# A change to a kernel

A Trainium2 kernel in Tile. Each change is traced through the code before it is run; then its result is given, and at the end why.

## The inputs

From the reference program:

~~~python
kernel_name = 'mk_gnn_preln_d2_gnn_r8_8c6726'
~~~

The reference program's inputs, by name, type and shape:

~~~text
x: float32 [6250, 128]
src: int32 [106250]
dst: int32 [106250]
L0_gnn_W: float32 [128, 128]
L0_gnn_b: float32 [128]
L1_gnn_Wq: float32 [128, 128]
L1_gnn_bq: float32 [128]
L1_gnn_Wk: float32 [128, 128]
L1_gnn_bk: float32 [128]
L1_gnn_Wv: float32 [128, 128]
L1_gnn_bv: float32 [128]
L1_gnn_gamma: float32 [128]
L1_gnn_beta: float32 [128]
~~~

## The kernel

This version passes the check below. Parts that the changes do not touch are left out, as marked.

~~~python
from contextlib import ExitStack
import concourse.bass as bass
import concourse.tile as tile
from concourse import mybir
from concourse._compat import with_exitstack
F32 = mybir.dt.float32
F16 = mybir.dt.float16
BF16 = mybir.dt.bfloat16
I32 = mybir.dt.int32
U16 = mybir.dt.uint16
U32 = mybir.dt.uint32
AF = mybir.ActivationFunctionType
# ... lines 13 to 16 left out
DVE = mybir.EngineType.DVE
PE = mybir.EngineType.PE
ACT = mybir.EngineType.Activation
# ... lines 20 to 29 left out
J = CELLS + FAR
# ... lines 31 to 36 left out
CN = 5
# ... lines 38 to 42 left out
CE = 3
# ... lines 44 to 48 left out
class Kernel:
# ... lines 50 to 57 left out
        self.NB = -(-self.N // P)
# ... lines 59 to 76 left out
    def setup(self, early):
        self.early = early
        nc, tc, ctx, NB, N = self.nc, self.tc, self.ctx, self.NB, self.N
        self.const = const = self.const_pool
        self.nodes = self.early.enter_context(tc.tile_pool(name="nodes", bufs=1))
        self.rows_of_l0 = self.early.enter_context(tc.tile_pool(name="gathered", bufs=5))
# ... lines 83 to 92 left out
        self.first_c = early.enter_context(ExitStack())
        self.hp = hp = self.first_c.enter_context(tc.tile_pool(name="head", bufs=1))
# ... lines 95 to 118 left out
        self.before = const.tile([P, P], F16, name="before")
        nc.vector.tensor_scalar(self.before, diff, 0.0, None, op0=OP.is_gt)
# ... lines 121 to 144 left out
        self.slot_f = const.tile([P, P], F32, name="slots")
# ... lines 146 to 171 left out
    def head(self):
        nc, tc, const, NB, NP, N, ER = self.nc, self.tc, self.const, self.NB, self.NP, self.N, self.ER
# ... lines 174 to 181 left out
        with self.first_c:
            hp = self.hp
            hw = self.first_c.enter_context(tc.tile_pool(name="headw", bufs=2))
            ps = self.first_c.enter_context(tc.tile_pool(name="headps", bufs=2, space=PSUM))
# ... lines 186 to 224 left out
            at = hp.tile([P, SEG, ENDS + 1], F32, name="at")
# ... lines 226 to 323 left out
    def starts(self, hp, ps, degs):
        nc, NB, n = self.nc, self.NB, PC + 1
# ... lines 326 to 337 left out
        at = hp.tile([P, n], F32, name="starts")
# ... lines 339 to 349 left out
        for k, first in enumerate((0, CN, n * P)):
            for a in range(CQ):
                nc.sync.dma_start(w[a * CW:(a + 1) * CW, k, :],
                                  bass.AP(tensor=o.tensor, offset=o.offset + first + a * P,
# ... lines 354 to 368 left out
    def layer0(self):
        nc, tc, NB, NP, N, E, EC, ER, ET = self.nc, self.tc, self.NB, self.NP, self.N, self.E, self.EC, self.ER, self.ET
# ... lines 371 to 387 left out
        with ExitStack() as l0c:
            l0k = l0c.enter_context(tc.tile_pool(name="l0k", bufs=1))
            l0 = l0c.enter_context(tc.tile_pool(name="l0", bufs=2))
            fin = l0c.enter_context(tc.tile_pool(name="fin", bufs=3))
            finps = l0c.enter_context(tc.tile_pool(name="finps", bufs=2, space=PSUM))
            l0ps = l0c.enter_context(tc.tile_pool(name="l0ps", bufs=2, space=PSUM))
            perm = l0c.enter_context(tc.tile_pool(name="perm", bufs=1, space=PSUM))
            cbps = l0c.enter_context(tc.tile_pool(name="cbps", bufs=2, space=PSUM))
# ... lines 396 to 451 left out
            def keys():
                s_i, d_i = self.rows["src"][:, :ER], self.rows["dst"][:, :ER]
                own = l0.tile([P, ER], F16, name="own16", tag="h16", bufs=2)
                nc.vector.tensor_tensor(own, d_i, s_i, op=OP.is_equal)
                nc.vector.scalar_tensor_tensor(own, own, 1.0, self.end, op0=OP.mult, op1=OP.mult,
# ... lines 457 to 459 left out
                r["from"] = l0k.tile([P, P], I32, name="from")
# ... lines 461 to 469 left out
                nc.vector.tensor_tensor(past, past, own, op=OP.add)
# ... lines 471 to 476 left out
                nc.vector.scalar_tensor_tensor(pair16, own, 64.0, t, op0=OP.mult, op1=OP.add)
# ... lines 478 to 681 left out
                lane = l0.tile([P, P], F16, name="win_lane", bufs=2)
                nc.scalar.copy(lane[:, :m], pt[:, P:P + m])
                let_go(k)
                wins[q] = [code, lane]
            counted, since = [], []
            def count_pair(b, j):
                q, m = b // CQ, CQ * CW
                code, lane = wins[q]
                w0 = b % CQ * CW + 2 * j
                oh = l0.tile([P, 2, 256], F16, name="wide", bufs=WIDE)
                ols = []
                for h in range(2):
                    w = w0 + h
                    if w % PT == 0:
                        n = min(PT, m - w)
                        wins["ol"] = l0.tile([P, P, PT], F16, name="win_ol", bufs=2)
                        nc.vector.tensor_tensor(wins["ol"][:, :, :n], self.lanes[:, :, :n],
                                                lane[:, None, w:w + n].to_broadcast([P, P, n]), op=OP.is_equal)
                    nc.vector.tensor_scalar(oh[:, h, :CN * NB], self.slot16[:, :CN * NB], code[:, w:w + 1], None,
                                            op0=OP.is_equal)
                    ols.append(wins["ol"][:, :, w % PT])
                counted.append((j, oh, ols))
                if len(counted) > CP:
                    put_counts()
            def put_counts():
                j, oh, ols = counted.pop(0)
                cb = cbps.tile([P, 512], F32, name="cb")
                since.append(j)
                for h in range(2):
                    nc.tensor.matmul(cb[:, h * CN * NB:(h + 1) * CN * NB], ols[h], oh[:, h, :CN * NB], start=True,
                                     stop=True)
                c0 = 2 * j * CN
                nc.scalar.copy(self.counts[:, c0:c0 + 2 * CN, :].rearrange("p n b -> p (n b)"), cb[:, :2 * CN * NB])
            prods, done, due = {}, {}, []
            def product(b, b0, b1):
                if b0 == 0:
                    load0(b)
                    prods[b] = cbps.tile([P, 512], F32, name="cb")
                for k in range(b0, b1):
                    for x in range(3):
                        nc.tensor.matmul(prods[b][:, :D], self.counts[:, :P, k], self.xwp[:, k, x, :],
                                         start=(k, x) == (0, 0), stop=(k, x) == (NB - 1, 2))
                if b1 == NB:
                    done[b] = prods.pop(b)
                    since.clear()
                    due.append(b)
            def take_products():
                while due:
                    b = due.pop(0)
                    own = loads[b][0]
                    nc.vector.tensor_add(own, own, done.pop(b)[:, :P])
                    chains.append([0, finish0(b)])
            todo = [(10, keys, 0)]
            todo += [(1.2, lambda b=b: counts(b, 1), 0) for b in range(NB + 1)] + [(1, offsets, 1)]
            todo += [(4, lambda i=i: rank(i), 0) for i in range((NB + 1) // 2)]
            todo.append((15, positions, 0))
            n0 = sum(c for c, _, _ in todo)
            todo += [(0.38, lambda t=t: place(t), 0) for t in range(EC)]
            todo += [(0.3, put, 0)] * LAG + [(6, unpack, 0)]
            for table, what, cols in ((lrow, "loc", NB * J), (drow, "rel", NB * CELLS)):
                todo += [(0.7, lambda a=(table, what, c, m): rows_of(a[0], r[a[1]], *a[2:]), 1)
                         for c, m in groups(cols, P)]
            todo.append((4, flags, 1))
            def pairs(b):
                return [(0.6, lambda j=j: count_pair(b, j), 0) for j in range(CW // 2)]
            def products(b):
                return [(0.5, lambda k=k, n=n: product(b, k, k + n), 0) for k, n in groups(NB, 9)]
            more = [(0.1, lambda: ask_windows(0), 0), (0.7, lambda: turn_windows(0), 1), (0.1, lambda: keep_windows(0), 0)]
            for b in range(PC):
                these = pairs(b)
                if b:
                    these[CP:CP] = products(b - 1)
                if b % CQ == CQ - 1 and b + 1 < PC:
                    q = (b + 1) // CQ
                    these.insert(2, (0.1, lambda q=q: ask_windows(q), 0))
                    these.insert(-6, (0.7, lambda q=q: turn_windows(q), 1))
                    these.insert(-3, (0.1, lambda q=q: keep_windows(q), 0))
                more += these
            more += [(0.2, put_counts, 0)] * CP + products(PC - 1)
            steps = self.NG0 - GA
# ... lines 762 to 768 stand in the diff
                stuck = []
                while True:
                    behind = [l for l in lists if l[0] and l[2] < l[1](k) and l not in stuck]
                    if not behind:
                        return
                    for l in behind:
                        c, f, wants = l[0][0]
                        if wants and not free() or l[0] is more and done and since:
                            stuck.append(l)
                            continue
                        l[0].pop(0)
                        l[2] += c
                        f()
            def advance():
                before = 99
                for c in chains[:]:
                    if c[0] + 2 <= before:
                        moved = next(c[1], 0)
                        if moved == 0:
                            chains.remove(c)
                            continue
                        c[0] += moved == 1
                    before = c[0]
            loads = {}
            def load0(b):
                own = fin.tile([P, D], F32, name="own", bufs=4)
                nc.sync.dma_start(own, gtab_v[:, b, :])
                xs = fin.tile([P, 1, D], F32, name="xs0", bufs=4)
                if b < NB - 1:
                    nc.sync.dma_start(xs[:, 0, :], self.x[b * P:(b + 1) * P, :])
                else:
                    nc.vector.memset(xs, 0.0)
                    nc.sync.dma_start(xs[:self.LAST, 0, :], self.x[b * P:N, :])
                loads[b] = own, xs
            def finish0(b):
                own, xs = loads.pop(b)
                if b >= PC:
                    if b + 1 < NB:
                        load0(b + 1)
                    mine = fin.tile([P, P], F32, name="mine")
                    nc.vector.tensor_copy(mine, acc[:, b * P - NODE0:(b + 1) * P - NODE0])
                    yield 1
                    while not free():
                        yield 2
                    po, k = bank()
                    nc.tensor.transpose(po[:, :P], mine, self.ident)
                    yield 1
                    nc.vector.tensor_add(own, own, po[:, :P])
                    let_go(k)
                nc.vector.scalar_tensor_tensor(own, own, self.dinv[:, b:b + 1], self.b0_r, op0=OP.mult, op1=OP.add)
                nc.vector.scalar_tensor_tensor(xs[:, 0, :], own, 0.0, xs[:, 0, :], op0=OP.max, op1=OP.add)
                nc.sync.dma_start(xtab_v[:, b, :], xs[:, 0, :])
                st = fin.tile([P, nc.vector.BN_STATS_DIM], F32, name="bn_st")
                mv = fin.tile([P, nc.vector.BN_AGGR_DIM], F32, name="bn_mv")
                nc.vector.bn_stats(st, xs[:, 0, :])
                nc.vector.bn_aggr(mv, st)
                rs = fin.tile([P, 1], F32, name="rs")
                nc.scalar.activation(rs, mv[:, 1:2], AF.Sqrt, bias=self.eps0)
                yield 1
                nc.vector.reciprocal(rs, rs)
                nm = fin.tile([P, 1], F32, name="nm")
                nc.vector.scalar_tensor_tensor(nm, mv[:, 0:1], -1.0, rs, op0=OP.mult, op1=OP.mult)
                hs = fin.tile([P, D], F32, name="hs")
                nc.scalar.activation(hs, xs[:, 0, :], AF.Relu, bias=nm, scale=rs)
                nc.sync.dma_start(htab_v[:, b, :], hs)
                yield 1
                while not free():
                    yield 2
                pw, k = bank()
                nc.tensor.transpose(pw[:, :P], hs, self.ident)
                hT = fin.tile([P, P], F32, name="hT")
                nc.scalar.copy(hT, pw[:, :P])
                yield 1
                nc.tensor.matmul(pw[:, P:4 * P], hT, self.wT.rearrange("p a b -> p (a b)"), start=True, stop=False)
                nc.tensor.matmul(pw[:, P:4 * P], self.onesb, self.biasp, start=False, stop=True)
                qkv = fin.tile([P, 3 * D], F32, name="kvout", bufs=2)
                nc.scalar.copy(qkv, pw[:, P:4 * P])
                let_go(k)
                q, kv = qkv[:, :D], qkv[:, D:]
                nc.sync.dma_start(kvtab_v[:, b, :], kv)
# ... lines 849 to 876 left out
            def add(g):
                c = (g - GA) // 8
                if (g - GA) % 8 == 0:
                    k = min(8, self.NG0 - g)
                    _, ats[c] = nc.values_load_multi_w_load_instructions(
                        to_i[0:1, g:g + k], engines=[DVE], min_val=0, max_val=NP - NODE0,
# ... lines 883 to 888 left out
            with ExitStack():
# ... lines 890 to 906 left out
                while chains or todo:
                    advance()
                    beside(2 * steps)
            assert not todo and not more and not blocks
    def layer1(self):
        nc, tc, NB = self.nc, self.tc, self.NB
# ... lines 913 to 918 left out
        with ExitStack() as l1c:
            l1k = l1c.enter_context(tc.tile_pool(name="l1k", bufs=1))
# ... lines 921 to 923 left out
            l1 = l1c.enter_context(tc.tile_pool(name="l1", bufs=2))
            pqp = l1c.enter_context(tc.tile_pool(name="pqp", bufs=3, space=PSUM))
            kvps = l1c.enter_context(tc.tile_pool(name="kvps", bufs=2, space=PSUM))
            ohps = l1c.enter_context(tc.tile_pool(name="ohps", bufs=2, space=PSUM))
            pop = l1c.enter_context(tc.tile_pool(name="pop", bufs=1, space=PSUM))
            identb, pid = self.identb, self.pid
            po2 = pop.tile([P, 2, 256], F32, name="po2")
            steps = [list(range(c, c + n)) for c, n in groups(J, G1)]
            near = [s for s in steps if s[-1] < CELLS]
            far = [s for s in steps if s[-1] >= CELLS]
            steps = []
            while far or near:
                if far:
                    steps.append(far.pop(0))
                if near:
                    steps.append(near.pop(0))
            units = [(b, k) for b in range(NB) for k in range(len(steps))]
# ... lines 941 to 951 left out
            def fetch(b, k):
# ... lines 953 to 955 left out
                tiles = steps[k]
# ... lines 957 to 975 left out
                        for i in range(c, c + w):
                            mine = [(h, x) for h in range(2) if 2 * tiles[i] + h < PB for x in range(3)]
                            for h, x in mine:
                                nc.tensor.matmul(pk[:, i - c, :], ohD[:, h, i * P:(i + 1) * P],
                                                 kvp[:, 2 * tiles[i] + h, x, :], start=(h, x) == mine[0],
                                                 stop=(h, x) == mine[-1])
                        nc.scalar.copy(kv[:, c:c + w, :], pk[:, :w, :])
                pq = pqp.tile([P, 512], F32, name="pq")
                for i in range(n):
                    left = ohT[:, i * P:(i + 1) * P]
                    for x in range(3):
                        nc.tensor.matmul(pq[:, i * D:(i + 1) * D], left, qb[:, x * D:(x + 1) * D], start=(x == 0),
                                         stop=(x == 2))
                ot = ohps.tile([P, G1, P], F32, name="ot")
                for i in range(n):
                    nc.tensor.matmul(ot[:, i, :], ohT[:, i * P:(i + 1) * P], identb, start=True, stop=True)
                oh = l1.tile([P, G1, P], F32, name="oh1", bufs=6)
                nc.scalar.copy(oh[:, :n, :], ot[:, :n, :])
                state[b, k] = [kv, oh, n, pq]
            def weigh(b, k):
                kv, oh, n, pq = state[b, k]
                pr = l1.tile([P, G1, D], F32, name="pr")
                nc.vector.tensor_mul(pr[:, :n, :], pq.rearrange("p (a b) -> p a b", b=D)[:, :n, :], kv[:, :n, :D])
                att = l1.tile([P, G1 * H], F32, name="att")
                nc.vector.tensor_reduce(att[:, :n * H], pr[:, :n, :].rearrange("p g (h d) -> p (g h) d", h=H),
                                        axis=AX.X, op=OP.add)
                nc.vector.tensor_scalar(att[:, :n * H], att[:, :n * H], -10.0, 10.0, op0=OP.max, op1=OP.min)
                ex = l1.tile([P, G1 * H], F32, name="ex", bufs=4)
                nc.scalar.activation(ex[:, :n * H], att[:, :n * H], AF.Exp)
                wv_ = l1.tile([P, G1, W], F32, name="wv_", bufs=4)
                nc.scalar.activation(wv_[:, :n, D:], att[:, :n * H].rearrange("p (g h) -> p g h", h=H), AF.Exp)
                state[b, k] = [kv, oh, n, ex, wv_]
            def gather_up(b, k):
                kv, oh, n, ex, wv_ = state.pop((b, k))
                ex = ex[:, :n * H].rearrange("p (g h) -> p g h", h=H)
                nc.vector.tensor_mul(wv_[:, :n, :D].rearrange("p g (h d) -> p g h d", h=H),
                                     kv[:, :n, D:].rearrange("p g (h d) -> p g h d", h=H),
                                     ex[:, :, :, None].to_broadcast([P, n, H, HD]))
                po = po2[:, b % 2, :W]
                for i in range(n):
                    nc.tensor.matmul(po, oh[:, i, :], wv_[:, i, :], start=(k == 0 and i == 0),
                                     stop=(k == len(steps) - 1 and i == n - 1))
                if k + 1 < len(steps):
                    return
                c0, cn = chunk[b]
                if b == c0:
                    self.nd = l1.tile([P, CL, W], F32, name="nd")
                nc.scalar.copy(self.nd[:, b - c0, :], po)
                if b + 1 == c0 + cn:
                    hs, x1, mine = ends.pop(c0)
                    finishes.append(self.finish1(l1, c0, cn, self.nd, mine, hs, x1))
                    while cn == 1 and finishes:
                        go_on()
            def own_edges(c0):
                cn = chunk[c0][1]
                hs = l1.tile([P, CL, D], F32, name="hs1")
                nc.sync.dma_start(hs[:, :cn, :], htab_v[:, c0:c0 + cn, :])
                x1 = l1.tile([P, CL, D], F32, name="x1")
                nc.sync.dma_start(x1[:, :cn, :], xtab_v[:, c0:c0 + cn, :])
                qo = l1.tile([P, CL, D], F32, name="qo", bufs=1)
                nc.sync.dma_start(qo[:, :cn, :], owntab_v[:, c0:c0 + cn, :])
                kvo = l1.tile([P, CL, 2 * D], F32, name="kvo", bufs=1)
                nc.sync.dma_start(kvo[:, :cn, :], kvtab_v[:, c0:c0 + cn, :])
                yield 1
                nc.vector.tensor_mul(qo[:, :cn, :], qo[:, :cn, :], kvo[:, :cn, :D])
                att = l1.tile([P, CL * H], F32, name="atto", bufs=1)
                nc.vector.tensor_reduce(att[:, :cn * H], qo[:, :cn, :].rearrange("p g (h d) -> p (g h) d", h=H),
                                        axis=AX.X, op=OP.add)
                nc.vector.tensor_scalar(att[:, :cn * H], att[:, :cn * H], -10.0, 10.0, op0=OP.max, op1=OP.min)
                yield 1
                mine = l1.tile([P, CL, W], F32, name="mine1")
                ends[c0] = hs, x1, mine
                nc.scalar.activation(mine[:, :cn, D:], att[:, :cn * H].rearrange("p (g h) -> p g h", h=H), AF.Exp)
                yield 1
                nc.vector.tensor_mul(mine[:, :cn, :D].rearrange("p g (h d) -> p g h d", h=H),
                                     kvo[:, :cn, D:].rearrange("p g (h d) -> p g h d", h=H),
                                     mine[:, :cn, D:, None].to_broadcast([P, cn, H, HD]))
            own, ends = iter(()), {}
            finishes = []
            def go_on():
# ... lines 1056 to 1068 stand in the diff
                    weigh(*units[i - 2])
                go_on()
                if 0 <= i - 4:
                    gather_up(*units[i - 4])
    def finish1(self, pool, g, n, nd, mine, hs, x1):
        nc, NB = self.nc, self.NB
        nc.vector.tensor_add(nd[:, :n, :], nd[:, :n, :], mine[:, :n, :])
        den = pool.tile([P, CL, H], F32, name="den")
        nc.vector.tensor_scalar(den[:, :n, :], nd[:, :n, D:], 1e-8, None, op0=OP.add)
        yield 1
        nc.vector.reciprocal(den[:, :n, :], den[:, :n, :])
        nc.vector.tensor_mul(nd[:, :n, :D].rearrange("p g (h d) -> p g h d", h=H),
                             nd[:, :n, :D].rearrange("p g (h d) -> p g h d", h=H),
                             den[:, :n, :, None].to_broadcast([P, n, H, HD]))
        yield 1
        nc.vector.tensor_add(hs[:, :n, :], hs[:, :n, :], nd[:, :n, :D])
        yield 1
        st = pool.tile([P, CL, nc.vector.BN_STATS_DIM], F32, name="bn_st")
        mv = pool.tile([P, CL, nc.vector.BN_AGGR_DIM], F32, name="bn_mv")
        for c, w in groups(n, 3):
            for b in range(c, c + w):
                nc.vector.bn_stats(st[:, b, :], hs[:, b, :])
                nc.vector.bn_aggr(mv[:, b, :], st[:, b, :])
            yield 1
        rs = pool.tile([P, CL], F32, name="rs")
        nc.scalar.activation(rs[:, :n], mv[:, :n, 1], AF.Sqrt, bias=self.eps1)
        nc.vector.reciprocal(rs[:, :n], rs[:, :n])
        nm = pool.tile([P, CL], F32, name="nm")
        nc.vector.scalar_tensor_tensor(nm[:, :n], mv[:, :n, 0], -1.0, rs[:, :n], op0=OP.mult, op1=OP.mult)
        for c, w in groups(n, 3):
            for b in range(c, c + w):
                nc.scalar.activation(hs[:, b, :], hs[:, b, :], AF.Identity, bias=nm[:, b:b + 1], scale=rs[:, b:b + 1])
            yield 1
        nc.vector.tensor_mul(hs[:, :n, :], hs[:, :n, :], self.gamma_r[:, None, :].to_broadcast([P, n, D]))
        yield 1
        nc.vector.tensor_add(hs[:, :n, :], hs[:, :n, :], self.beta_r[:, None, :].to_broadcast([P, n, D]))
        yield 1
        nc.vector.tensor_add(hs[:, :n, :], hs[:, :n, :], x1[:, :n, :])
        full = min(n, NB - 1 - g)
        if full:
            nc.sync.dma_start(self.out[g * P:(g + full) * P, :].rearrange("(b p) f -> p b f", p=P), hs[:, :full, :])
        if full < n:
            nc.sync.dma_start(self.out[(NB - 1) * P:self.N, :], hs[:self.LAST, n - 1, :])
    def general(self):
        nc, tc, N, E, NB, NP, LAST, EC = self.nc, self.tc, self.N, self.E, self.NB, self.NP, self.LAST, self.ER
        GT = 8
        NT = -(-((E + NB * (P - 1)) // P) // GT) * GT
        NG = NT // GT
        HT = NT // 2
        assert HT <= 512 and NT <= 1024 and EC <= 2048
        SKIP = "a count of at most NB blocks, worked out on the chip"
        ident, before, upto = self.ident, self.before, self.upto
        b0_r, gamma_r, beta_r, bqkv_r, wT, w0_sb = (self.b0_r, self.gamma_r, self.beta_r, self.bqkv_r, self.wT,
                                                    self.w0_sb)
        eps0, eps1 = self.eps0, self.eps1
        out = self.out
        with ExitStack() as ctx:
            const = ctx.enter_context(tc.tile_pool(name="gconst", bufs=1))
            nodes = ctx.enter_context(tc.tile_pool(name="gnodes", bufs=1))
            xs = nodes.tile([P, NB, D], F32, name="gxs")
            room = const.tile([P, 5 * NT], I32, name="groom")
            slot_f = const.tile([P, NT], F32, name="gslot_f")
            nc.gpsimd.iota(slot_f, pattern=[[1, NT]], base=0, channel_multiplier=0,
                           allow_small_or_imprecise_dtypes=True)
            slot16 = self.slot16[:, :NT]
            lane_f, lane16 = slot_f[:, :P], slot16[:, :P]
            ones = const.tile([P, EC], F16, name="gones")
            nc.vector.memset(ones, 1.0)
            rows = {}
            def slot(i):
                return room[:, i * NT:(i + 1) * NT]
            small = ctx.enter_context(tc.tile_pool(name="gsmall", bufs=2))
            first = ctx.enter_context(ExitStack())
            keys = first.enter_context(tc.tile_pool(name="gkeys", bufs=1))
            for name, a in (("dst", self.dstp), ("src", self.srcp)):
                rows[name] = keys.tile([P, EC], I32, name=f"g{name}_i")
                nc.sync.dma_start(rows[name], bass.AP(tensor=a.tensor, offset=a.offset, ap=[[EC, P], [1, EC]]))
            work = first.enter_context(tc.tile_pool(name="gwork", bufs=2))
            dram = ctx.enter_context(tc.tile_pool(name="gdram", bufs=1, space=DRAM))
            psum = ctx.enter_context(tc.tile_pool(name="gpsum", bufs=2, space=PSUM))
# ... lines 1149 to 1325 left out
            with perm_pool as perm:
# ... lines 1327 to 1332 left out
                todo = [(lambda b=b: count(r1, b)) for b in range(NB)]
                todo.append(lambda: offsets(1, r1))
                todo += [(lambda b=b: rank(r1, b)) for b in range(NB)]
                todo.append(lambda: positions(r1))
                todo += [(lambda t=t: place(r1, pp1, t)) for t in range(EC)]
                todo.append(lambda: unpack(1, r1, pp1))
# ... lines 1339 to 1341 left out
                with tc.tile_pool(name="l0", bufs=2) as l0:
                    for g in range(NG):
# ... lines 1344 to 1348 left out
                        _, at = nc.values_load_multi_w_load_instructions(
                            r0["acc_at"][0:1, t0:t0 + GT], engines=[DVE], min_val=0, max_val=NB * W,
                            skip_runtime_bounds_check_because=SKIP)
                        for half, name in ((0, "ps_a"), (1, "ps_b")):
                            ps = psum.tile([P, 512], F32, name=name)
                            for i in range(4):
                                j = half * 4 + i
                                nc.tensor.matmul(ps[:, i * D:(i + 1) * D], oh[:, j, :], gt[:, j, :], start=True, stop=True)
                            for i in range(4):
                                a = acc[:, bass.ds(at[half * 4 + i], D)]
                                nc.vector.tensor_add(a, a, ps[:, i * D:(i + 1) * D])
                        while done < len(todo) * (g + 1) // NG:
                            todo[done]()
                            done += 1
            first.close()
            second = ctx.enter_context(tc.tile_pool(name="second", bufs=2))
# ... lines 1365 to 1391 left out
            with tc.tile_pool(name="l1", bufs=2) as l1, tc.tile_pool(name="psum1", bufs=2, space=PSUM) as psum1:
                for g in range(NT // G1):
# ... lines 1394 to 1397 left out
                    if g % 2 == 0:
                        _, at8 = nc.values_load_multi_w_load_instructions(
                            r1["acc_at"][0:1, t0:t0 + 8], engines=[DVE], min_val=0, max_val=NB * W,
                            skip_runtime_bounds_check_because=SKIP)
                        _, qat8 = nc.values_load_multi_w_load_instructions(
                            r1["q_at"][0:1, t0:t0 + 8], engines=[PE], min_val=0, max_val=NB * D,
# ... lines 1404 to 1426 left out
                    for half, name in ((0, "ps_a"), (1, "ps_b")):
                        ps = psum.tile([P, 512], F32, name=name)
                        for i in range(2):
                            j = half * 2 + i
                            nc.tensor.matmul(ps[:, i * W:(i + 1) * W], oh[:, j, :], wv_[:, j, :], start=True, stop=True)
                        for i in range(2):
                            a = acc[:, bass.ds(at[half * 2 + i], W)]
# ... lines 1434 to 1457 left out
    def build(self):
        self.const_pool = self.ctx.enter_context(self.tc.tile_pool(name="const", bufs=1))
        self.dram = self.ctx.enter_context(self.tc.tile_pool(name="dram", bufs=1, space=DRAM))
        with ExitStack() as early:
# ... lines 1462 to 1489 left out
        tiles = -(-cols // G0) * G0
# ... lines 1491 to 1507 left out
~~~

## The check

Each version is built for the chip and then run in the instruction-level simulator with its race detector on. The run must end, and the outputs must be finite and agree with the reference within bounds. A version can fail by a data race, a semaphore race, a deadlock, NaN or inf, wrong values, a read of memory that it has not written, or a refusal by the build. The simulator fills memory that was never written with NaN and refuses most reads of bytes that still belong to an earlier tile. Tile gives a tile its slot at its first write; tiles of one tag take their slots in the order in which the code first writes them, while other ready work may be reordered; a deadlock over slots is found when the kernel is built.

## Change 1, to the kernel above

~~~diff
--- before.py
+++ after.py
@@ -762,7 +762,7 @@
             half = steps * 15 // 32
             n1 = sum(c for c, _, _ in todo) - n0
             n2 = sum(c for c, _, _ in more)
-            lists = [[todo, lambda k: n0 * min(k / half, 1) + n1 * max(0, (k - half) / (steps - 5 - half)), 0.0],
+            lists = [[todo, lambda k: n0 * min(k / half, 1) + n1 * max(0, (k - half) / (steps - 9 - half)), 0.0],
                      [more, lambda k: n2 * (k - 1) / (half - 1), 0.0]]
             chains = []
             def beside(k):
@@ -1056,13 +1056,18 @@
                 if finishes and next(finishes[0], 0) == 0:
                     finishes.pop(0)
             chunk = {b: (c, n) for c, n in groups(NB - CE, CL) + groups(NB, 1)[NB - CE:] for b in range(c, c + n)}
+            ordered = l1c.enter_context(ExitStack())
+            ordered.enter_context(tc.manual_schedule(engines={mybir.EngineType.SP}))
             load(0)
             for i in range(len(units) + 4):
                 if i < len(units):
+                    if units[i] == (NB - CE - 1, 0):
+                        ordered.close()
                     fetch(*units[i])
-                    first = chunk[units[i][0]][0] == units[i][0]
+                    c0, cn = chunk[units[i][0]]
+                    first = units[i][0] == c0 + (2 if c0 == 0 and cn > 3 else 0)
                     if first and units[i][1] == 0:
-                        own = own_edges(units[i][0])
+                        own = own_edges(c0)
                     if first or units[i][1] == 0:
                         next(own, 0)
                 if 0 <= i - 2 < len(units):
~~~

### Trace

1. The diff, hunk by hunk.
   - Hunk 1: the pace lambda of `todo` in layer 0 divides by `steps - 9 - half` instead of `steps - 5 - half`. It alters when the closures of `n1` are called. No tile, tag or index changes.
   - Hunk 2a: `ordered` holds `tc.manual_schedule(engines={mybir.EngineType.SP})` from `load(0)` until unit `(NB - CE - 1, 0)`. It touches the order of SP DMAs: loads, `hs1`, `x1`, `qo`, `kvo` and the stores to `out`.
   - Hunk 2b: `first` for chunk 0 moves from block 0 to block 2 when `cn > 3`, and `own_edges` receives `c0`.

2. Hunk 1. Does a steeper pace break a dependence or an assert? The term is 0 at k = half and reaches n1 at k = steps-9 instead of steps-5. In `beside`, items still leave by `l[0].pop(0)`, in list order, and `if wants and not free()` still defers those that need a bank. The tail `while chains or todo:` with `beside(2 * steps)` still drains. The divisor is about 17/32 of steps minus 9, positive for steps of 18 or more. The value of steps is in left-out lines. More closures run per group, with the same tiles in the same order within the list. The interleave with `more` shifts, but the printed `more` items after `half` are already used up: its target is n2 at k = half. The bodies of `place`, `rows_of` and `flags` are left out.

3. Hunk 2b, counting calls. Does the later `own_edges` finish before `ends.pop(c0)`? The generator has three yields, so four `next` calls complete it, and `ends[c0]` is set on the third. `first` holds for every k of its block, giving len(steps) calls there. A one-block chunk such as NB-1 gets only len(steps) calls in all, and the unchanged code needs its fourth (the multiply into `mine`), so len(steps) is at least 4. Chunk 0 therefore completes inside block 2. Its pop comes at the last block, at least block 3, plus four units. The order holds.

4. Before block 2: in blocks 0 and 1, `next(own, 0)` acts on `iter(())` and returns 0. For cn of 3 or less the offset is 0, as before. Later chunks have `c0 != 0`, so they start at c0. Chunk 1 starts at block cn, at least 4, after chunk 0's generator is exhausted; replacing `own` loses nothing. `qo` and `kvo` (bufs=1) have had their last reads coded by then.

5. Hunk 2a. Can in-order SP put a DMA ahead of one it waits for? The candidate is `hs1` with two slots: chunk c+2's load waits for chunk c's store from `hs`, itself on SP. Were the load coded first, SP would stop for ever. Let u be the last unit of chunk c. `gather_up` runs at i = u+4, and `go_on` advances `finish1` from u+5. For n = 4 the yields are 3 + 2 + 2 + 2 = 9, so the tenth call, at u+14, codes the store. Chunk c+2 starts after the blocks of chunk c+1: with four blocks and four steps, u+17. The store is coded first. Larger n adds two calls per three blocks against four units per block, so the margin grows. CL itself is left out; `cn > 3` indicates at least 4.

6. The short chunks at the end: block NB-2's load needs the slot of the last large chunk, whose store may be coded later because blocks NB-3 and NB-2 are one block long. Does SP order bite there? `ordered.close()` runs before `fetch` of block NB-CE-1 = NB-4, so all three single chunks load outside the region. A short last chunk has its predecessor two chunks back already stored by step 5's count. This closes.

7. Other SP DMAs: the stores wait on VectorE work coded earlier, which needs only earlier loads. Loads in `fetch` wait on readers in TensorE or VectorE; `gather_up(i-4)` and `weigh(i-2)` need data fetched at earlier units, not a later SP DMA. The lines of `load` are left out.

8. DRAM reads of `htab_v`, `xtab_v`, `kvtab_v` follow layer 0's writes. The Trainium skill says DMAs on one queue are not ordered by completion; Tile's tracked semaphores still order these, since the region fixes issue order only. Closing `ordered` early leaves an empty stack for `l1c`.

9. The riskiest new access is the ordered `hs1` load, closed by `ordered.close()` before the single chunks and by the count in step 5. No fault follows from the printed lines; the forecast is a pass, with the left-out loads the remaining doubt.

Verdict before the run: it passes the check (chance of passing: 73 in 100).

### Result

The version passed the check.

## Why change 1 passed

A near version deadlocked:

~~~text
DeadlockException: Deadlock detected!
Tile hs1_30154 (needed by I-30155, InstDMACopy from kernel.py::1032) is waiting for a slot of tag 'hs1' (without tag= or offset=, a tile's tag is its name) of pool 'l1' (bufs=2); all of that tag's slots are held by hs1_27993, hs1_29838.
If the tiles on a line above must be live at the same time, raise bufs= for their tag or give some of them another tag.
  line 1506, in kernel: with tile.TileContext(nc) as tc:
~~~

From that version to this one:

~~~diff
--- before.py
+++ after.py
@@ -1057,8 +1057,11 @@
                     finishes.pop(0)
             chunk = {b: (c, n) for c, n in groups(NB - CE, CL) + groups(NB, 1)[NB - CE:] for b in range(c, c + n)}
-            l1c.enter_context(tc.manual_schedule(engines={mybir.EngineType.SP}))
+            ordered = l1c.enter_context(ExitStack())
+            ordered.enter_context(tc.manual_schedule(engines={mybir.EngineType.SP}))
             load(0)
             for i in range(len(units) + 4):
                 if i < len(units):
+                    if units[i] == (NB - CE - 1, 0):
+                        ordered.close()
                     fetch(*units[i])
                     c0, cn = chunk[units[i][0]]
~~~

The weak place is the second single-block chunk, NB-2. `hs1` has two slots, so its load needs the slot of the last large chunk, whose store to `out` is also an SP DMA.

Let u be that large chunk's last unit and S = `len(steps)`. Chunk NB-2 codes its load at u+1+S. The large chunk's `finish1` is advanced by `go_on` from u+5, so at most S-4 calls precede that load. At the latest, `while cn == 1 and finishes` in `gather_up` codes the store at u+S+4, after NB-3's last unit. With few steps the store is coded after the load. Kept in code order on SP, the load waits for a slot that only a later SP DMA frees.

`ordered.close()`, run before `fetch` of unit (NB-4, 0), ends that order before any single chunk loads.

The near version kept SP ordered throughout and stopped at `hs1_30154`, with `hs1_27993` and `hs1_29838` holding both slots. The id gaps, 1845 and then 316, likely mean the large chunk, NB-3 and NB-2. The message names the waiting DMA, the tag and the tiles that hold its slots, but not the SP order; the code gives the rule: a slot must not be freed by a DMA ordered behind the load that needs it. The build found the near fault, so no program reached a chip. Between large chunks, step 5's order applies: the store is coded first.

The trace in hindsight. Step 6 decided it: the last large chunk's store can be coded after NB-2's load, which needs its slot, and `ordered.close()` comes first. The near version's deadlock confirms this. Step 5's count recounts correctly: 9 yields for n = 4, a tenth call at u+14, the next load at u+17 with four steps; CL and the true step count are left out. Step 2 overstates: "already used up". The target does reach n2 at k = half, but `stuck.append(l)` can leave items of `more` waiting. Steps 7 and 8 rested on left-out lines of `load` and `fetch` and on the statement that the region fixes issue order only; the pass settles these for this check's build and simulator run, as it does the pacing doubt of step 2.

To carry over. When a DMA queue is held to code order, check for each load into a tag with few slots that the store freeing its slot is coded earlier, especially where chunks shrink at the loop's end.
